# Expert phase of the MoE feed-forward: loops unrolled, all expert inputs kept in SBUF, deeper output ring

A Trainium2 kernel in raw Bass, reviewed for correctness before it was run.

## The reference

~~~python
import numpy as np
import jax
import jax.numpy as jnp
def _softmax(x, axis=-1):
    return jax.nn.softmax(x, axis=axis)
def _gelu(x):
    return jax.nn.gelu(x, approximate=True)
def _silu(x):
    return jax.nn.silu(x)
def _sigmoid(x):
    return jax.nn.sigmoid(x)
def _layernorm(x, axis=-1, eps=1e-05):
    m = jnp.mean(x, axis=axis, keepdims=True)
    v = jnp.var(x, axis=axis, keepdims=True)
    return (x - m) / jnp.sqrt(v + eps)
def _scatter_add(tgt, idx, src, axis=0):
    return tgt.at[idx].add(src)
def _segment_sum(src, seg, n):
    return jax.ops.segment_sum(src, seg, n)
kernel_name = 'mk_macaron_d1_jaxref_r4_a7f883'
def setup_inputs(seed: int=0):
    np.random.seed(seed)
    _w = jnp.asarray
    def _L0_attn_setup():
        import jax, jax.numpy as jnp
        import numpy as np
        HEADS = 16
        EPS = 1e-08
        def _attention(x, Wq, Wkv, Wo, heads=HEADS, causal=True, eps=EPS):
            B, N, D = x.shape
            dh = D // heads
            q = x @ Wq.T
            k, v = jnp.split(x @ Wkv.T, 2, axis=-1)
            def split_heads(t):
                return t.reshape(B, N, heads, dh).transpose(0, 2, 1, 3)
            q, k, v = map(split_heads, (q, k, v))
            q = q * dh ** (-0.5)
            sim = jnp.einsum('bhid,bhjd->bhij', q, k)
            mask_value = -jnp.finfo(sim.dtype).max
            if causal:
                causal_mask = jnp.triu(jnp.ones((N, N), dtype=bool), 1)
                sim = jnp.where(causal_mask, mask_value, sim)
            m = jax.lax.stop_gradient(jnp.max(sim, axis=-1, keepdims=True))
            e = jnp.exp(sim - m)
            num = jnp.einsum('bhij,bhjd->bhid', e, v)
            den = jnp.sum(e, axis=-1, keepdims=True) + eps
            out = num / den
            out = out.transpose(0, 2, 1, 3).reshape(B, N, D)
            return out @ Wo.T
        key = jax.random.key(seed)
        k0, k1, k2, k3 = jax.random.split(key, 4)
        B, N, D = (2, 512, 256)
        x = jax.random.normal(k0, (B, N, D), jnp.float32)
        Wq = jax.random.normal(k1, (D, D), jnp.float32) * 0.02
        Wkv = jax.random.normal(k2, (2 * D, D), jnp.float32) * 0.02
        Wo = jax.random.normal(k3, (D, D), jnp.float32) * 0.02
        return {'x': x, 'Wq': Wq, 'Wkv': Wkv, 'Wo': Wo}
    _L0_attn_in = _L0_attn_setup()
    def _L0_ffn_setup():
        import jax, jax.numpy as jnp
        import numpy as np
        H = 256
        E = 8
        B, S = (4, 512)
        key = jax.random.key(seed)
        k1, k2, k3, k4 = jax.random.split(key, 4)
        x = jax.random.normal(k1, (B, S, H), dtype=jnp.float32)
        wg = jax.random.normal(k2, (H, E), dtype=jnp.float32) * 0.02
        W = jax.random.normal(k3, (E, H, H), dtype=jnp.float32) * 0.02
        b = jax.random.normal(k4, (E, H), dtype=jnp.float32) * 0.02
        return {'x': x, 'wg': wg, 'W': W, 'b': b}
    _L0_ffn_in = _L0_ffn_setup()
    _d = {'L0_attn_x': _L0_attn_in['x'], 'L0_attn_Wq': _L0_attn_in['Wq'], 'L0_attn_Wkv': _L0_attn_in['Wkv'], 'L0_attn_Wo': _L0_attn_in['Wo'], 'L0_ffn_wg': _L0_ffn_in['wg'], 'L0_ffn_W': _L0_ffn_in['W'], 'L0_ffn_b': _L0_ffn_in['b']}
    _x0 = _d['L0_attn_x']
    _d['L0_attn_x'] = jax.random.normal(jax.random.fold_in(jax.random.key(seed), 1), (2, 2048, 256), dtype=_x0.dtype)
    del _x0
    return _d
def reference(L0_attn_x, L0_attn_Wq, L0_attn_Wkv, L0_attn_Wo, L0_ffn_wg, L0_ffn_W, L0_ffn_b):
    def _L0_attn_ref(x, Wq, Wkv, Wo):
        import jax, jax.numpy as jnp
        import numpy as np
        HEADS = 16
        EPS = 1e-08
        def _attention(x, Wq, Wkv, Wo, heads=HEADS, causal=True, eps=EPS):
            B, N, D = x.shape
            dh = D // heads
            q = x @ Wq.T
            k, v = jnp.split(x @ Wkv.T, 2, axis=-1)
            def split_heads(t):
                return t.reshape(B, N, heads, dh).transpose(0, 2, 1, 3)
            q, k, v = map(split_heads, (q, k, v))
            q = q * dh ** (-0.5)
            sim = jnp.einsum('bhid,bhjd->bhij', q, k)
            mask_value = -jnp.finfo(sim.dtype).max
            if causal:
                causal_mask = jnp.triu(jnp.ones((N, N), dtype=bool), 1)
                sim = jnp.where(causal_mask, mask_value, sim)
            m = jax.lax.stop_gradient(jnp.max(sim, axis=-1, keepdims=True))
            e = jnp.exp(sim - m)
            num = jnp.einsum('bhij,bhjd->bhid', e, v)
            den = jnp.sum(e, axis=-1, keepdims=True) + eps
            out = num / den
            out = out.transpose(0, 2, 1, 3).reshape(B, N, D)
            return out @ Wo.T
        return _attention(x, Wq, Wkv, Wo)
    def _L0_ffn_ref(x, wg, W, b):
        import jax, jax.numpy as jnp
        import numpy as np
        H = 256
        E = 8
        B, S = (4, 512)
        Bb, Ss, Hh = x.shape
        Ee = wg.shape[1]
        T = Bb * Ss
        C = T // Ee
        xt = x.reshape(T, Hh)
        logits = xt @ wg
        probs = jax.nn.softmax(logits, axis=-1)
        idx = jnp.argmax(probs, axis=-1)
        mask = jax.nn.one_hot(idx, Ee, dtype=xt.dtype)
        locations = jnp.cumsum(mask, axis=0) - mask
        mask = mask * (locations < C).astype(xt.dtype)
        gate = jnp.sum(probs * mask, axis=-1)
        loc_s = jnp.sum(locations * mask, axis=-1).astype(jnp.int32)
        loc_oh = jax.nn.one_hot(loc_s, C, dtype=xt.dtype)
        dispatch = mask[:, :, None] * loc_oh[:, None, :]
        combine = gate[:, None, None] * dispatch
        exp_in = jnp.einsum('tec,th->ech', dispatch, xt)
        exp_out = jnp.einsum('ech,efh->ecf', exp_in, W) + b[:, None, :]
        out = jnp.einsum('tec,ecf->tf', combine, exp_out)
        return out.reshape(Bb, Ss, Hh)
    x = L0_attn_x
    x = x + 0.5 * _L0_ffn_ref(_layernorm(x, axis=-1), L0_ffn_wg, L0_ffn_W, L0_ffn_b)
    x = x + _L0_attn_ref(_layernorm(x, axis=-1), L0_attn_Wq, L0_attn_Wkv, L0_attn_Wo)
    x = x + 0.5 * _L0_ffn_ref(_layernorm(x, axis=-1), L0_ffn_wg, L0_ffn_W, L0_ffn_b)
    return x
_drawn_inputs = setup_inputs
def setup_inputs(seed=0):
    import zlib
    import numpy as np
    out = dict(_drawn_inputs(seed))
    spreads = {}
    factors = {'L0_attn_Wq': 8.0, 'L0_attn_Wkv': 8.0, 'L0_attn_Wo': 8.0, 'L0_ffn_b': 8.0}
    for name, (base, spread) in spreads.items():
        noise = np.random.default_rng([zlib.crc32(name.encode()), seed]).standard_normal(out[name].shape)
        drawn = base * np.exp(spread * noise) if base else spread * noise
        out[name] = jnp.asarray(drawn.astype(out[name].dtype))
    for name, factor in factors.items():
        out[name] = (out[name] * factor).astype(out[name].dtype)
    return out
~~~

## The kernel before

This version passed the check below.

Parts that the change does not touch are left out, as marked.

~~~python
from contextlib import ExitStack
import concourse.bass as bass
from concourse import mybir
P = 128
BATCH, SEQ, D = 2, 2048, 256
HEADS, EXPERTS = 16, 8
DH = D // HEADS
TOKENS = BATCH * SEQ
TILES = TOKENS // P
CAP = TOKENS // EXPERTS
KC = D // P
BT = 4
BLOCK = BT * P
BLOCKS = TOKENS // BLOCK
LN_EPS = 1e-5
DEN_EPS = 1e-8
SCALE = DH ** -0.5
NEG = -3.0e38
GH = 4
GROUPS = BATCH * HEADS // GH
GF = GH * DH
PARTS = 3
ROWS = 6 * DH
AROWS = ROWS + PARTS
WIN = 512
WINS = SEQ // WIN
QT = SEQ // P
UNITS = [(w, kb) for w in range(WINS) for kb in range((w + 1) * WIN // P)]
NU = len(UNITS)
ERING = 4
CHUNKS = [(t, h, c, min(WIN, (t + 1) * P - c * WIN))
          for t in range(QT) for h in range(GH) for c in range(t // BT + 1)]
NC_ = len(CHUNKS)
EARLY_T = 12
EARLY_CHUNKS = sum(1 for c in CHUNKS if c[0] < EARLY_T)
RING = 3
AHEAD = 20
EARLY_JOB = 5
QROWS = [(0, 3, 0, False), (3, 2, 1, False), (5, 1, 2, False)]
KROWS = [(0, 3, 0, True), (3, 2, 0, True), (5, 1, 0, False)]
PROJECT_CHUNKS = [(4, 4, 4)] * 2 + [(5, 6, 7)] * 4
QDMAS = len(QROWS) + len(KROWS)
ROUNDS = 4
ROW = D + 2
NOBODY = 1 << 24
ALU = mybir.AluOpType
ACT = mybir.ActivationFunctionType
AX = mybir.AxisListType
F32 = mybir.dt.float32
BF16 = mybir.dt.bfloat16
I32 = mybir.dt.int32
ds = bass.ds
class Core:
    pass
def sems(nc, stack, *names):
    return [stack.enter_context(nc.semaphore(n)) for n in names]
def in_pairs(eng, count, body):
    for s in range(2):
        body(0, s)
    with eng.Fori(1, count // 2) as k:
        for s in range(2):
            body(k, s)
def wait_free(eng, sem, value):
    if not isinstance(value, int) or value:
        eng.wait_ge(sem, value)
def wait_alone(eng, sem, value, passed):
    eng.wait_ge(sem, value)
    eng.sem_inc(passed, 1)
def fill_slots(eng, m, xs, filled):
    per = P * (TILES // 4)
    for k in range(4):
        eng.dma_start(xs[k * per:(k + 1) * per, :].rearrange("(p a) d -> p (a d)", p=P),
                      m.empty[:, :, :].rearrange("p a d -> p (a d)")).then_inc(filled, 16)
def constants(nc, m, io):
    with ExitStack() as st:
        made, zeroed, ones_made = sems(nc, st, "c_made", "c_zeroed", "c_ones")
        block = st.enter_context(nc.Block())
        per = TILES // ROUNDS
        @block.sync
        def _(sp):
# ... lines 81 to 87 left out
        def _(dve):
            nc.vector.memset(m.empty[:, :, 0:D], 0.0).then_inc(zeroed, 1)
            nc.vector.memset(m.empty[:, :, D:ROW].bitcast(I32), NOBODY).then_inc(zeroed, 1)
            nc.vector.memset(m.ones_b[:, :], 1.0).then_inc(ones_made, 1)
            nc.vector.memset(m.neghalf[:, :], -0.5).then_inc(ones_made, 1)
        @block.gpsimd
        def _(pool):
            nc.gpsimd.memset(m.ident_f[:, :], 0.0).then_inc(made, 1)
            nc.gpsimd.memset(m.ident_b[:, :], 0.0).then_inc(made, 1)
            nc.gpsimd.memset(m.before[:, :], 1.0).then_inc(made, 1)
            nc.gpsimd.memset(m.maskneg[:, :], 0.0).then_inc(made, 1)
            pool.wait_ge(made, 4)
            nc.gpsimd.affine_select(out=m.ident_f[:, :], in_=m.ident_f[:, :], compare_op=ALU.not_equal, fill=1.0,
                                    base=0, pattern=[[-1, P]], channel_multiplier=1).then_inc(made, 1)
# ... lines 102 to 107 left out
            for e in range(EXPERTS):
                nc.gpsimd.memset(m.rank[:, :, e:e + 1], float(EXPERTS - e)).then_inc(made, 1)
class Moments:
    def __init__(self, nc, stack, tag, m, rounds):
        def sb(name, shape):
            return stack.enter_context(nc.sbuf_tensor(f"{tag}_{name}", shape, F32))
# ... lines 114 to 119 left out
    def vector(self, dve, r):
# ... lines 121 to 125 left out
        mean0, m20, mean1, m21 = (self.stats[:, at, n] for n in (1, 2, 4, 5))
        nc.vector.tensor_tensor(a, mean0, mean1, ALU.add).then_inc(self.sum_done, 1)
        nc.vector.tensor_tensor(b, mean0, mean1, ALU.subtract).then_inc(self.sum_done, 1)
        nc.vector.tensor_tensor(c, m20, m21, ALU.add).then_inc(self.sum_done, 1)
        dve.wait_ge(self.sum_done, 3 * r + 3)
        nc.vector.tensor_scalar(self.mean[:, at], a, 0.5, None, ALU.mult).then_inc(self.step, 1)
        nc.vector.scalar_tensor_tensor(out=d, in0=b, scalar=0.25, in1=b, op0=ALU.mult, op1=ALU.mult)\
            .then_inc(self.step, 1)
        dve.wait_ge(self.step, 3 * r + 2)
        nc.vector.scalar_tensor_tensor(out=a, in0=c, scalar=1.0 / D, in1=d, op0=ALU.mult, op1=ALU.add)\
            .then_inc(self.step, 1)
        dve.wait_ge(self.step, 3 * r + 3)
        nc.vector.tensor_scalar(self.var_eps[:, at], a, LN_EPS, None, ALU.add).then_inc(self.var_done, 1)
    def gpsimd(self, pool, r):
        at = slice(r * self.n, (r + 1) * self.n)
        pool.wait_ge(self.var_done, r + 1)
        self.nc.gpsimd.tensor_tensor(self.rstd[:, at], self.var_eps[:, at], self.m.neghalf[:, at], ALU.pow)\
            .then_inc(self.rstd_done, 1)
    def normalise(self, out, i):
        return self.nc.vector.tensor_scalar(out, self.m.X[:, ds(i, 1), :].rearrange("p o d -> p (o d)"),
                                            self.mean[:, ds(i, 1)], self.rstd[:, ds(i, 1)], ALU.subtract, ALU.mult)
def moe(nc, m, tag, layer, target, io):
    xs = m.XS[layer]
    RT = TILES // ROUNDS
    RE = RT * EXPERTS
    with ExitStack() as st:
        def sb(name, shape, dt):
            return st.enter_context(nc.sbuf_tensor(f"{tag}_{name}", shape, dt))
        def sem(*names):
            return sems(nc, st, *(f"{tag}_{n}" for n in names))
        mo = Moments(nc, st, tag, m, ROUNDS)
        rows = sb("rows", [P, TILES, ROW], F32)
        xt = sb("xt", [P, 2, 2, KC, BLOCK], F32)
        wg = sb("wg", [P, KC, EXPERTS], F32)
        z, ez, pick, ranked, at = (sb(n, [P, ROUNDS, RT, EXPERTS], F32) for n in ("z", "ez", "pick", "ranked", "at"))
        mask = sb("mask", [P, ROUNDS, RT, EXPERTS], BF16)
        before = sb("count", [P, ROUNDS + 1, EXPERTS], F32)
        lmax, se, gate, cm, loc, keep, locc, base, slotf, drop = (
            sb(n, [P, ROUNDS, RT], F32) for n in
            ("lmax", "se", "gate", "cm", "loc", "keep", "locc", "base", "slotf", "drop"))
        slot = sb("slot", [P, TILES], I32)
        weights = sb("we", [P, EXPERTS, KC, D], F32)
        bias = sb("be", [P, EXPERTS, D], F32)
        xe = sb("xe", [P, 2, BT, ROW], F32)
        marks = sb("marks", [P, 2, BT, 2], F32)
        xet = sb("xet", [P, 2, KC, BLOCK], F32)
        ye = sb("ye", [P, 2, BT, D], F32)
        xtp = st.enter_context(nc.psum_tensor(f"{tag}_xtp", [P, 2, KC, BLOCK], F32))
        pos = st.enter_context(nc.psum_tensor(f"{tag}_pos", [P, ROUNDS, P], F32))
        yp = st.enter_context(nc.psum_tensor(f"{tag}_yp", [P, 2, 2 * D], F32))
        lgp = st.enter_context(nc.psum_tensor(f"{tag}_lg", [P, 2 * D], F32))
        lg = [lgp[:, 0:RE], yp[:, 0, 0:RE]]
        (wg_loaded, counted, numbered, xn_ready, xtp_ready, xt_ready, lg_ready, chain, z_ready, ez_ready,
         mask_ready, pos_ready, slot_ready, scattered, w_loaded, xe_in0, xe_in1, xetp_ready, xet_ready, yp_ready,
         yp_read, ye_ready, marks_ready, added0, added1, x_stored, passed) = sem(
            "wg_loaded", "counted", "numbered", "xn_ready", "xtp_ready", "xt_ready", "lg_ready", "chain", "z_ready",
            "ez_ready", "mask_ready", "pos_ready", "slot_ready", "scattered", "w_loaded", "xe_in0", "xe_in1",
            "xetp_ready", "xet_ready", "yp_ready", "yp_read", "ye_ready", "marks_ready", "added0", "added1",
            "x_stored", "passed")
        xe_in, added = (xe_in0, xe_in1), (added0, added1)
        block = st.enter_context(nc.Block())
        @block.sync
        def _(sp):
            sp.dma_start(wg[:, :, :], io["wg"].rearrange("(c p) e -> p c e", p=P)).then_inc(wg_loaded, 16)
            if layer == 0:
                for r in range(ROUNDS):
                    sp.wait_ge(m.x_in[r], 16)
            sp.dma_start(target.rearrange("(i p) d -> p i d", p=P), m.X[:, :, :]).then_inc(x_stored, 16)
            sp.wait_ge(scattered, 16 * TILES)
            def step(k, s):
                wait_free(sp, xetp_ready, k * 2)
                wait_free(sp, marks_ready, k * 2)
                sp.dma_start(xe[:, s, :, :], xs[ds((k * 2 + s) * CAP, CAP), :].rearrange("(t p) d -> p t d", p=P))\
                    .then_inc(xe_in[s], 16)
            in_pairs(sp, EXPERTS, step)
        @block.vector
        def _(dve):
            steps = [0]
            def link(ins):
                steps[0] += 1
                ins.then_inc(chain, 1)
                dve.wait_ge(chain, steps[0])
            def normalise(r):
                dve.wait_ge(mo.rstd_done, r + 1)
                for i in range(r * RT, (r + 1) * RT):
                    mo.normalise(rows[:, i, 0:D], i).then_inc(xn_ready, 1)
            def wide(a, r):
                return a[:, r, :].unsqueeze(2).to_broadcast([P, RT, EXPERTS])
            def choose(r):
                dve.wait_ge(lg_ready, r + 1)
# ... lines 216 to 222 left out
                nc.vector.tensor_tensor(mask[:, r, :, :], ranked[:, r, :, :], wide(cm, r), ALU.is_equal)\
                    .then_inc(mask_ready, 1)
            def place(r):
                tiles = slice(r * RT, (r + 1) * RT)
                dve.wait_ge(ez_ready, r + 1)
                link(nc.vector.tensor_reduce(se[:, r, :], ez[:, r, :, :], AX.X, ALU.add))
                link(nc.vector.reciprocal(gate[:, r, :], se[:, r, :]))
                link(nc.vector.tensor_scalar(base[:, r, :], cm[:, r, :], -float(CAP), float(CAP * EXPERTS),
                                             ALU.mult, ALU.add))
                dve.wait_ge(pos_ready, r + 1)
                dve.wait_ge(mask_ready, r + 1)
                counts = pos[:, r, 0:RE].rearrange("p (i e) -> p i e", e=EXPERTS)
                link(nc.vector.tensor_tensor(at[:, r, :, :], counts,
# ... lines 236 to 246 left out
                nc.vector.tensor_tensor(slot[:, tiles], slotf[:, r, :], drop[:, r, :], ALU.add)\
                    .then_inc(slot_ready, 1)
            nc.vector.memset(before[:, 0, :], 0.0).then_inc(counted, 1)
            dve.wait_ge(counted, 1)
            def moments(r):
                if r < ROUNDS:
                    if layer == 0:
                        dve.wait_ge(m.x_in[r], 16)
                    mo.vector(dve, r)
            moments(0)
            moments(1)
            normalise(0)
            normalise(1)
            for r in range(ROUNDS):
                moments(r + 2)
                choose(r)
                if r + 2 < ROUNDS:
                    normalise(r + 2)
                place(r)
            dve.wait_ge(w_loaded, 32)
            def step(k, s):
                e = k * 2 + s
                dve.wait_ge(xe_in[s], k * 16 + 16)
                wait_free(dve, added[s], k * (16 * BT))
                nc.vector.tensor_copy(marks[:, s, :, :], xe[:, s, :, D:ROW]).then_inc(marks_ready, 1)
                for u in range(2):
                    dve.wait_ge(yp_ready, e * 2 + (u + 1))
                    pair = ye[:, s, 2 * u:2 * u + 2, :]
                    nc.vector.tensor_tensor(pair, yp[:, u, :].rearrange("p (t d) -> p t d", d=D),
                                            bias[:, ds(e, 1), :].to_broadcast([P, 2, D]), ALU.add).then_inc(yp_read, 1)
                    if u == 0:
                        dve.wait_ge(marks_ready, e + 1)
                    dve.wait_ge(yp_read, e * 2 + (u + 1))
                    for t in range(2 * u, 2 * u + 2):
                        nc.vector.tensor_scalar(ye[:, s, t, :], ye[:, s, t, :], marks[:, s, t, 1:2], None, ALU.mult)\
                            .then_inc(ye_ready, 1)
            in_pairs(dve, EXPERTS, step)
        @block.gpsimd
        def _(pool):
            nc.gpsimd.iota(rows[:, :, D].bitcast(I32), pattern=[[P, TILES]], base=0, channel_multiplier=1)\
                .then_inc(numbered, 1)
            pool.wait_ge(numbered, 1)
            def scatter(r):
                pool.wait_ge(slot_ready, r + 1)
                for i in range(r * RT, (r + 1) * RT):
                    nc.gpsimd.indirect_dma_start(
                        out=xs[:, :], out_offset=bass.IndirectOffsetOnAxis(ap=slot[:, i:i + 1], axis=0),
                        in_=rows[:, i, :], in_offset=None, bounds_check=TOKENS - 1,
                        oob_is_err=False).then_inc(scattered, 16)
            mo.gpsimd(pool, 0)
            mo.gpsimd(pool, 1)
            for r in range(ROUNDS):
                if r + 2 < ROUNDS:
                    mo.gpsimd(pool, r + 2)
                if r == 0:
                    pool.wait_ge(m.filled[layer], 16 * 4)
                scatter(r)
            pool.wait_ge(x_stored, 16)
            def step(k, s):
                for t in range(BT):
                    wait_alone(pool, ye_ready, (k * 2 + s) * BT + (t + 1), passed)
                    nc.gpsimd.indirect_dma_start(
                        out=target, out_offset=bass.IndirectOffsetOnAxis(ap=marks[:, s, t, 0:1].bitcast(I32), axis=0),
                        in_=ye[:, s, t, :], in_offset=None, bounds_check=TOKENS - 1, oob_is_err=False,
                        compute_op=ALU.add).then_inc(added[s], 16)
            in_pairs(pool, EXPERTS, step)
            for s in range(2):
                pool.wait_ge(added[s], EXPERTS // 2 * BT * 16)
        @block.scalar
        def _(act):
            act.dma_start(weights[:, :, :, :], io["w_t"].rearrange("e (c p) f -> p e c f", p=P)).then_inc(w_loaded, 16)
            act.dma_start(bias[:, :, :], io["b"].unsqueeze(0).to_broadcast([P, EXPERTS, D])).then_inc(w_loaded, 16)
            def exps(r):
                act.wait_ge(z_ready, r + 1)
                nc.scalar.activation(ez[:, r, :, :], z[:, r, :, :], ACT.Exp).then_inc(ez_ready, 1)
            for r in range(ROUNDS):
                if r:
                    exps(r - 1)
                for b in range(2):
                    act.wait_ge(xtp_ready, 2 * r + b + 1)
                    if r >= 2:
                        act.wait_ge(lg_ready, r - 1)
                    nc.scalar.activation(xt[:, r % 2, b, :, :], xtp[:, b, :, :], ACT.Copy).then_inc(xt_ready, 1)
            exps(ROUNDS - 1)
            if layer == 0:
                fill_slots(act, m, m.XS[1], m.filled[1])
            def step(k, s):
                act.wait_ge(xetp_ready, k * 2 + s + 1)
                wait_free(act, yp_ready, k * 4)
                nc.scalar.activation(xet[:, s, :, :], xtp[:, s, :, :], ACT.Copy).then_inc(xet_ready, 1)
            in_pairs(act, EXPERTS, step)
            if layer == 0:
                act.wait_ge(m.filled[1], 16 * 4)
        @block.tensor
        def _(pe):
            def turn(r):
                for b in range(2):
                    for t in range(BT):
                        i = 2 * BT * r + b * BT + t
                        if t == 0:
                            pe.wait_ge(xn_ready, i + BT)
                            if r:
                                pe.wait_ge(xt_ready, 2 * r - 1 + b)
                        for c in range(KC):
                            last = pe.transpose(xtp[:, b, c, t * P:(t + 1) * P], rows[:, i, c * P:(c + 1) * P],
                                                m.ident_f[:, :])
                    last.then_inc(xtp_ready, 1)
            def logits(r):
                for b in range(2):
                    pe.wait_ge(xt_ready, 2 * r + b + 1)
                    for t in range(BT):
                        i = b * BT + t
                        for c in range(KC):
                            last = pe.matmul(lg[r % 2][:, i * EXPERTS:(i + 1) * EXPERTS], xt[:, r % 2, b, c, t * P:(t + 1) * P],
                                             wg[:, c, :], start=(c == 0), stop=(c == KC - 1))
                last.then_inc(lg_ready, 1)
            def count(r):
                pe.wait_ge(mask_ready, r + 1)
                pe.matmul(pos[:, r, 0:RE], m.before[:, :], mask[:, r, :, :].rearrange("p i e -> p (i e)"),
                          start=True, stop=False)
# ... lines 367 to 369 left out
                              mask[:, r, i:i + 1, :].to_broadcast([P, later, EXPERTS]), start=False,
                              stop=(i == RT - 2))
                for i in range(RT):
                    last = pe.matmul(pos[:, r, RE:RE + EXPERTS], m.ones_b[:, :], mask[:, r, i, :], start=(i == 0),
                                     stop=(i == RT - 1))
                last.then_inc(pos_ready, 1)
            pe.wait_ge(wg_loaded, 16)
            for r in range(ROUNDS):
                turn(r)
                if r:
                    count(r - 1)
                logits(r)
            count(ROUNDS - 1)
            pe.wait_ge(w_loaded, 32)
            pe.wait_ge(xt_ready, 2 * ROUNDS)
            def turn_expert(k, s):
                pe.wait_ge(xe_in[s], k * 16 + 16)
                wait_free(pe, xet_ready, k * 2)
                for c in range(KC):
                    for t in range(BT):
                        last = pe.transpose(xtp[:, s, c, t * P:(t + 1) * P], xe[:, s, t, c * P:(c + 1) * P],
                                            m.ident_f[:, :])
                last.then_inc(xetp_ready, 1)
            def products(k, s):
                e = k * 2 + s
                pe.wait_ge(xet_ready, e + 1)
                for u in range(2):
                    if not isinstance(e, int) or e:
                        pe.wait_ge(yp_read, e * 2 + (u - 1))
                    for t in range(2):
                        for c in range(KC):
                            tok = (2 * u + t) * P
                            last = pe.matmul(yp[:, u, t * D:(t + 1) * D], xet[:, s, c, tok:tok + P],
                                             weights[:, ds(e, 1), c, :], start=(c == 0), stop=(c == KC - 1))
                    last.then_inc(yp_ready, 1)
            def pair(k, more):
                turn_expert(k, 1)
                products(k, 0)
                if more:
                    turn_expert(k + 1, 0)
                products(k, 1)
            turn_expert(0, 0)
            pair(0, True)
            with pe.Fori(1, EXPERTS // 2 - 1) as k:
                pair(k, True)
            pair(EXPERTS // 2 - 1, False)
def load_quarter(eng, m, b, hg, s, w):
    for buf, dram, rows in ((m.Q[s], m.QK[0], QROWS), (m.K[s], m.QK[1], KROWS)):
        for r0, n, part, successive in rows:
            src = dram[b * WINS + w, :, :].rearrange("(c g) t -> c g t", c=PARTS)[
                part:part + (n if successive else 1), ds(hg * GF, GF), :].rearrange("c (d h) t -> c d (h t)", h=GH)
            if n > 1 and not successive:
                src = src.to_broadcast([n, DH, GH * WIN])
            eng.dma_start(buf[r0 * DH:(r0 + n) * DH, w, :, :].rearrange("r h t -> r (h t)"), src)\
                .then_inc(m.quarter[s][w], 16)
def chunk_scores(pe, m, s, k, bank, visit):
    t, h, c, width = CHUNKS[k]
    w = t // BT
    if k == 0 or CHUNKS[k - 1][0] // BT != w:
        pe.wait_ge(m.quarter[s][w], visit * (16 * QDMAS))
    return pe.matmul(bank[:, 0:width], m.Q[s][0:ROWS, w, h, t % BT * P:(t % BT + 1) * P],
# ... lines 431 to 442 left out
def project(nc, m, io):
# ... lines 444 to 446 left out
    with ExitStack() as st:
        def sb(name, shape, dt):
            return st.enter_context(nc.sbuf_tensor(f"pr_{name}", shape, dt))
# ... lines 450 to 456 left out
        xtp = st.enter_context(nc.psum_tensor("pr_xtp", [P, KC, BLOCK], F32))
        qkp = [st.enter_context(nc.psum_tensor(f"pr_{n}p", [P, KC * BLOCK], F32)) for n in "qk"]
        vp = qkp[0][:, :].rearrange("p (t d) -> p t d", d=D)
        bank = [st.enter_context(nc.psum_tensor(f"pr_b{r}", [P, WIN], F32)) for r in range(2)]
# ... lines 461 to 476 left out
        def _(dve):
# ... lines 478 to 484 left out
            def split(j, n):
# ... lines 486 to 491 left out
                nc.vector.scalar_tensor_tensor(out=rest[:, s, n, :], in0=qkp[n][:, :], scalar=scale[n], in1=first,
                                               op0=ALU.mult, op1=ALU.subtract).then_inc(rest1[n], 1)
                maxima(1)
                dve.wait_ge(rest1[n], j + 1)
# ... lines 496 to 526 left out
        @block.gpsimd
        def _(pool):
            def third_parts(j):
                s = j % 2
                if j >= 2:
                    pool.wait_ge(stored[s], j // 2 * (dmas * 16))
                for n in range(2):
                    pool.wait_ge(part2[n], j + 1)
                    nc.gpsimd.tensor_tensor(parts[:, s, n, 2, :], rest[:, s, n, :], parts[:, s, n, 1, :], ALU.subtract)\
                        .then_inc(part3[n], 1)
            for r in range(2):
                mo.gpsimd(pool, r)
            for n, fill in enumerate([(m.part_max[s][:, :, :], NEG) for s in range(2)]
                                     + [(m.K[s][ROWS:AROWS, :, :, :], 1.0) for s in range(2)]
                                     + [(m.V[s][:, :, DH:2 * DH], 1.0) for s in range(2)]):
                if n:
                    pool.wait_ge(filled, n)
                else:
                    pool.wait_ge(mo.rstd_done, 2)
                nc.gpsimd.memset(*fill).then_inc(filled, 1)
                if n == 3:
                    pool.wait_ge(filled, 4)
                    mo.gpsimd(pool, 2)
                    third_parts(0)
# ... lines 551 to 554 left out
        @block.scalar
        def _(act):
            for n, name in enumerate(("wq_t", "wk_t", "wv_t")):
                act.dma_start(w[:, n, :, :], io[name].rearrange("(c p) f -> p c f", p=P)).then_inc(w_loaded, 16)
            def copy_turned(j):
                act.wait_ge(xtp_ready, j + 1)
                if j >= 2:
                    act.wait_ge(v_ready, j - 1)
                nc.scalar.activation(xt[:, j % 2, :, :], xtp[:, :, :], ACT.Copy).then_inc(xt_ready, 1)
            copy_turned(0)
            for j in range(BLOCKS):
                if j + 1 < BLOCKS:
                    copy_turned(j + 1)
                if j >= 2:
                    act.wait_ge(stored[j % 2], j // 2 * (dmas * 16))
                for n in range(2):
                    act.wait_ge(qk_ready[n], j + 1)
                    nc.scalar.activation(parts[:, j % 2, n, 0, :], qkp[n][:, :], ACT.Copy, scale=scale[n])\
                        .then_inc(part1[n], 1)
                act.wait_ge(v_ready, j + 1)
                nc.scalar.activation(vals[:, j % 2, :, :], vp[:, :, :], ACT.Copy).then_inc(v_out, 1)
        @block.tensor
        def _(pe):
            def turn(j):
                pe.wait_ge(xn_ready, j * BT + BT)
                for c in range(KC):
                    for t in range(BT):
                        last = pe.transpose(xtp[:, c, t * P:(t + 1) * P], ring[:, j % 2, t, c * P:(c + 1) * P],
                                            m.ident_f[:, :])
                last.then_inc(xtp_ready, 1)
            def maxima(j, place, turn, turns):
                n = after[j][place]
# ... lines 587 to 591 left out
            turn(0)
            pe.wait_ge(w_loaded, 16 * 3)
            for j in range(BLOCKS):
                s = j % 2
# ... lines 596 to 598 left out
                for n in range(2):
# ... lines 600 to 603 left out
                    for co in range(KC):
                        for c in range(KC):
                            last = pe.matmul(qkp[n][:, co * BLOCK:(co + 1) * BLOCK], w[:, n, c, co * P:(co + 1) * P],
                                             xt[:, s, c, :], start=(c == 0), stop=(c == KC - 1))
                            if (co, c) == (KC - 1, KC - 1):
                                last.then_inc(qk_ready[n], 1)
                            maxima(j, n, co * KC + c, KC * KC)
                pe.wait_ge(rest1[0], j + 1)
                for t in range(BT):
# ... lines 613 to 615 left out
                    if t == BT - 1:
                        last.then_inc(v_ready, 1)
                    maxima(j, 2, t, BT)
        @block.sync
# ... lines 620 to 639 left out
def attend(nc, m):
    with ExitStack() as st:
        def sb(name, shape, dt):
            return st.enter_context(nc.sbuf_tensor(f"at_{name}", shape, dt))
        def ps(name, shape, dt=F32):
            return st.enter_context(nc.psum_tensor(f"at_{name}", shape, dt))
# ... lines 646 to 663 left out
        DIAG = sum(1 for w, kb in UNITS if kb * P >= w * WIN)
# ... lines 665 to 674 left out
        SPLIT_LATE, SPLIT_EARLY = unit_of(("own", NC_ - 1)), unit_of(("next", EARLY_CHUNKS - 1))
# ... lines 676 to 679 left out
        PER_GROUP = sum(len(u) for u in jobs)
        BEFORE = 1 + AHEAD
# ... lines 682 to 698 left out
        def last_use(g, number):
# ... lines 700 to 704 left out
            return jobs_done(g, max(m for m in range(before) if m % RING == number) - before + 1)
        def groups(eng, body):
            body(0, 0, True)
            with eng.Fori(0, GROUPS // 2 - 1) as i:
# ... lines 709 to 711 left out
        LAST = sum(len(u) for u in listed(False))
# ... lines 713 to 715 left out
        def _(sp):
# ... lines 717 to 724 left out
            def max_rows_in(g, s, early):
# ... lines 726 to 728 left out
                if not isinstance(g, int) or g:
                    wait_alone(sp, rows_early if early else rows_late, per_group(g, 16), passed)
                wait_alone(sp, rows_ready, done, passed)
                sp.dma_start(dram.rearrange("c r x -> r c x"), max_rows[0:(w1 - w0) * GH * BT, :, :])\
                    .then_inc(rows_stored, 16)
                sp.wait_ge(rows_stored, done * 16)
                sp.dma_start(Q[s][ROWS:AROWS, w0:w1, :, :].rearrange("c w h t -> c (w h t)"),
                             dram.rearrange("c r x -> c (r x)")).then_inc(rows_early if early else rows_late, 16)
            def step(g, s, nxt, nb=None, nh=None):
                max_rows_in(g, s, False)
                if nxt:
# ... lines 740 to 753 left out
        @block.gpsimd
        def _(pool):
            def lay_values(g, s):
                wait_alone(pool, v_in, per_group(g, 16, 16), passed)
                nc.gpsimd.tensor_copy(V[s][:, :, 0:DH], v_raw[:, :, :].rearrange("p k (h d) -> p (k h) d", d=DH))\
                    .then_inc(v_laid, 1)
            def step(g, s, nxt):
                for n, (w, kb) in enumerate(UNITS):
# ... lines 762 to 764 left out
                    if off < 0:
                        continue
                    wait_alone(pool, exp_done, raised(g, 2 * NU, 2 * n + 2), passed)
                    tri = ex[n % ERING][:, :, off:off + P]
                    nc.gpsimd.affine_select(out=tri, in_=tri, compare_op=ALU.is_ge, fill=0.0, base=0,
# ... lines 770 to 772 left out
        @block.scalar
        def _(act):
            def window_out(g, w, job):
                act.wait_ge(pv_done, raised(g, NU, first_unit[w + 1] if w < WINS - 1 else NU))
                if job is not None:
                    act.wait_ge(job_ready, job)
                nc.scalar.activation(osb[:, :], sums[:, :], ACT.Copy).then_inc(o_out, 1)
            def step(g, s, nxt):
                def turned(w):
                    return jobs_done(g, number_of(nxt, ("window", w - 1)) + 1)
                for n, (w, kb) in enumerate(UNITS):
                    off = max(0, kb * P - w * WIN)
                    act.wait_ge(pv_done, raised(g, NU, n - ERING + 1))
                    for half in range(2):
                        act.wait_ge(scores_ready, per_group(g, 2 * NU, 2 * n + half + 1))
                        nc.scalar.activation(ex[n % ERING][:, 2 * half:2 * half + 2, off:WIN],
                                             score[half][:, :, off:WIN], ACT.Exp).then_inc(exp_done, 1)
# ... lines 790 to 798 left out
        def _(dve):
            def chunk(g, s, number, k):
                if on_diagonal(k):
                    if last_use(g, number) is not None:
                        dve.wait_ge(job_read, last_use(g, number))
                    wait_alone(dve, job_ready, jobs_done(g, number + 1), passed)
                else:
                    dve.wait_ge(job_ready, jobs_done(g, number + 1))
                chunk_maximum(nc, m, s, k, bank[number % RING], junk[:, number % RING, :]).then_inc(job_read, 1)
            def split(g, s, early, read, turned):
# ... lines 809 to 824 left out
                link(nc.vector.tensor_tensor(max_parts[:, 2, 0:n], left[:, 0:n], max_parts[:, 1, 0:n], ALU.subtract))
            def rows_out(g, number, early):
                n = GH * (EARLY_T if early else QT - EARLY_T)
                dve.wait_ge(job_ready, jobs_done(g, number + 1))
                if g is not None:
                    dve.wait_ge(rows_stored, per_group(g, 32, 32 if early else 16))
                nc.vector.tensor_copy(max_rows[0:n, :, :], bank[number % RING][0:n, 0:PARTS * P // 2].bitcast(BF16)
                                      .rearrange("r (c x) -> r c x", c=PARTS)).then_inc(rows_ready, 1)
                dve.wait_ge(rows_ready, 1 if g is None else per_group(g, 2, 3 if early else 2))
                dve.sem_inc(job_read, 1)
            def normalise(at, g, number, w):
# ... lines 836 to 838 left out
                nc.vector.tensor_scalar(den[:, 0, :], view[:, :, 1, 0:1].rearrange("p n f -> p (n f)"), DEN_EPS, None,
                                        ALU.add).then_inc(norm_step, 1)
                dve.wait_ge(norm_step, start + 1)
                nc.vector.reciprocal(den[:, 1, :], den[:, 0, :]).then_inc(norm_step, 1)
                dve.wait_ge(norm_step, start + 2)
                nc.vector.tensor_tensor(
                    m.AT[:, ds(g * QT + w * BT, BT), :].rearrange("p t (h d) -> p (t h) d", h=GH), view[:, :, 0, :],
                    den[:, 1, :].unsqueeze(2).to_broadcast([P, BT * GH, DH]), ALU.mult).then_inc(job_read, 1)
            def null_job(number):
                dve.wait_ge(job_ready, jobs_done(0, number + 1))
# ... lines 849 to 879 left out
        def _(pe):
# ... lines 881 to 886 left out
            def rows(g, number, early, split_count):
                n = GH * (EARLY_T if early else QT - EARLY_T)
                free(g, number)
                wait_alone(pe, max_step, split_count, passed)
                for c in range(PARTS):
                    last = pe.transpose(bank[number % RING][0:n, c * P // 2:(c + 1) * P // 2].bitcast(BF16),
                                        max_parts[:, c, 0:n], m.ident_b[:, :])
                last.then_inc(job_ready, 1)
            def window(at, g, number, w):
                free(at, number)
                pe.wait_ge(o_out, raised(g, WINS, w + 1))
                for t in range(BT):
                    last = pe.transpose(bank[number % RING][:, t * P:(t + 1) * P], osb[:, t * P:(t + 1) * P],
                                        m.ident_f[:, :])
                last.then_inc(job_ready, 1)
            def pv(g, s, n):
                w, kb = UNITS[n]
# ... lines 904 to 911 left out
                for h in range(GH):
                    last = pe.matmul(sums[32 * h:32 * h + 32, off:WIN], V[s][:, kb * GH + h, :],
                                     ex[n % ERING][:, h, off:WIN],
                                     start=(kb == 0), stop=(kb == (w + 1) * WIN // P - 1))
                last.then_inc(pv_done, 1)
            def null_job(number):
                pe.wait_ge(job_read, jobs_done(0, number))
# ... lines 919 to 970 left out
def output(nc, m, io):
    with ExitStack() as st:
        def sb(name, shape, dt):
            return st.enter_context(nc.sbuf_tensor(f"op_{name}", shape, dt))
# ... lines 975 to 977 left out
        atp = st.enter_context(nc.psum_tensor("op_atp", [P, 2, KC, BLOCK], F32))
        yp = st.enter_context(nc.psum_tensor("op_yp", [P, 2, BT, D], F32))
# ... lines 980 to 1033 left out
def build(nc, io):
    with ExitStack() as st:
        def sb(name, shape, dt, stack=st):
            return stack.enter_context(nc.sbuf_tensor(name, shape, dt))
        def dram(name, shape, dt):
            return nc.dram_tensor(name, shape, dt, kind="Internal").ap()
# ... lines 1040 to 1071 left out
def kernel(**inputs):
# ... lines 1073 to 1092 left out
    io = {n: nc.dram_tensor(n, a.shape, mybir.dt.from_np(a.dtype), kind="ExternalInput").ap()
          for n, a in arrays.items()}
    io["out"] = nc.dram_tensor("out", (TOKENS, D), F32, kind="ExternalOutput").ap()
# ... lines 1096 to 1099 left out
~~~

## The change

The expert phase of `moe` ran in pairs inside a runtime loop, with two slots each for expert inputs, row marks and outputs. The change unrolls the eight experts in Python and gives each its own `xe` buffer and load semaphore, so every expert's rows can be fetched once the scatter has landed. Token numbers and gates are read straight from `xe`, which removes the `marks` copy. A four-slot `ye` ring leaves more time for the accumulating stores, and the `xtp` and `xet` waits are reduced to what a two-slot ring needs.

~~~diff
--- before.py
+++ after.py
@@ -53,17 +53,8 @@
 class Core:
     pass
 def sems(nc, stack, *names):
     return [stack.enter_context(nc.semaphore(n)) for n in names]
-def in_pairs(eng, count, body):
-    for s in range(2):
-        body(0, s)
-    with eng.Fori(1, count // 2) as k:
-        for s in range(2):
-            body(k, s)
-def wait_free(eng, sem, value):
-    if not isinstance(value, int) or value:
-        eng.wait_ge(sem, value)
 def wait_alone(eng, sem, value, passed):
     eng.wait_ge(sem, value)
     eng.sem_inc(passed, 1)
 def fill_slots(eng, m, xs, filled):
@@ -146,8 +137,9 @@
                                             self.mean[:, ds(i, 1)], self.rstd[:, ds(i, 1)], ALU.subtract, ALU.mult)
 def moe(nc, m, tag, layer, target, io):
     xs = m.XS[layer]
     RT = TILES // ROUNDS
+    YRING = 4
     RE = RT * EXPERTS
     with ExitStack() as st:
         def sb(name, shape, dt):
             return st.enter_context(nc.sbuf_tensor(f"{tag}_{name}", shape, dt))
@@ -165,25 +157,24 @@
             ("lmax", "se", "gate", "cm", "loc", "keep", "locc", "base", "slotf", "drop"))
         slot = sb("slot", [P, TILES], I32)
         weights = sb("we", [P, EXPERTS, KC, D], F32)
         bias = sb("be", [P, EXPERTS, D], F32)
-        xe = sb("xe", [P, 2, BT, ROW], F32)
-        marks = sb("marks", [P, 2, BT, 2], F32)
+        xe = sb("xe", [P, EXPERTS, BT, ROW], F32)
         xet = sb("xet", [P, 2, KC, BLOCK], F32)
-        ye = sb("ye", [P, 2, BT, D], F32)
+        ye = sb("ye", [P, YRING, BT, D], F32)
         xtp = st.enter_context(nc.psum_tensor(f"{tag}_xtp", [P, 2, KC, BLOCK], F32))
         pos = st.enter_context(nc.psum_tensor(f"{tag}_pos", [P, ROUNDS, P], F32))
         yp = st.enter_context(nc.psum_tensor(f"{tag}_yp", [P, 2, 2 * D], F32))
         lgp = st.enter_context(nc.psum_tensor(f"{tag}_lg", [P, 2 * D], F32))
         lg = [lgp[:, 0:RE], yp[:, 0, 0:RE]]
         (wg_loaded, counted, numbered, xn_ready, xtp_ready, xt_ready, lg_ready, chain, z_ready, ez_ready,
-         mask_ready, pos_ready, slot_ready, scattered, w_loaded, xe_in0, xe_in1, xetp_ready, xet_ready, yp_ready,
-         yp_read, ye_ready, marks_ready, added0, added1, x_stored, passed) = sem(
+         mask_ready, pos_ready, slot_ready, scattered, w_loaded, xetp_ready, xet_ready, yp_ready,
+         yp_read, ye_ready, x_stored) = sem(
             "wg_loaded", "counted", "numbered", "xn_ready", "xtp_ready", "xt_ready", "lg_ready", "chain", "z_ready",
-            "ez_ready", "mask_ready", "pos_ready", "slot_ready", "scattered", "w_loaded", "xe_in0", "xe_in1",
-            "xetp_ready", "xet_ready", "yp_ready", "yp_read", "ye_ready", "marks_ready", "added0", "added1",
-            "x_stored", "passed")
-        xe_in, added = (xe_in0, xe_in1), (added0, added1)
+            "ez_ready", "mask_ready", "pos_ready", "slot_ready", "scattered", "w_loaded",
+            "xetp_ready", "xet_ready", "yp_ready", "yp_read", "ye_ready", "x_stored")
+        xe_in = sem(*(f"xe_in{e}" for e in range(EXPERTS)))
+        added = sem(*(f"added{n}" for n in range(YRING)))
         block = st.enter_context(nc.Block())
         @block.sync
         def _(sp):
             sp.dma_start(wg[:, :, :], io["wg"].rearrange("(c p) e -> p c e", p=P)).then_inc(wg_loaded, 16)
@@ -191,14 +182,11 @@
                 for r in range(ROUNDS):
                     sp.wait_ge(m.x_in[r], 16)
             sp.dma_start(target.rearrange("(i p) d -> p i d", p=P), m.X[:, :, :]).then_inc(x_stored, 16)
             sp.wait_ge(scattered, 16 * TILES)
-            def step(k, s):
-                wait_free(sp, xetp_ready, k * 2)
-                wait_free(sp, marks_ready, k * 2)
-                sp.dma_start(xe[:, s, :, :], xs[ds((k * 2 + s) * CAP, CAP), :].rearrange("(t p) d -> p t d", p=P))\
-                    .then_inc(xe_in[s], 16)
-            in_pairs(sp, EXPERTS, step)
+            for e in range(EXPERTS):
+                sp.dma_start(xe[:, e, :, :], xs[e * CAP:(e + 1) * CAP, :].rearrange("(t p) d -> p t d", p=P))\
+                    .then_inc(xe_in[e], 16)
         @block.vector
         def _(dve):
             steps = [0]
             def link(ins):
@@ -263,25 +251,22 @@
                 if r + 2 < ROUNDS:
                     normalise(r + 2)
                 place(r)
             dve.wait_ge(w_loaded, 32)
-            def step(k, s):
-                e = k * 2 + s
-                dve.wait_ge(xe_in[s], k * 16 + 16)
-                wait_free(dve, added[s], k * (16 * BT))
-                nc.vector.tensor_copy(marks[:, s, :, :], xe[:, s, :, D:ROW]).then_inc(marks_ready, 1)
+            for e in range(EXPERTS):
+                dve.wait_ge(xe_in[e], 16)
+                if e >= YRING:
+                    dve.wait_ge(added[e % YRING], e // YRING * (16 * BT))
                 for u in range(2):
                     dve.wait_ge(yp_ready, e * 2 + (u + 1))
-                    pair = ye[:, s, 2 * u:2 * u + 2, :]
+                    pair = ye[:, e % YRING, 2 * u:2 * u + 2, :]
                     nc.vector.tensor_tensor(pair, yp[:, u, :].rearrange("p (t d) -> p t d", d=D),
-                                            bias[:, ds(e, 1), :].to_broadcast([P, 2, D]), ALU.add).then_inc(yp_read, 1)
-                    if u == 0:
-                        dve.wait_ge(marks_ready, e + 1)
+                                            bias[:, e:e + 1, :].to_broadcast([P, 2, D]), ALU.add).then_inc(yp_read, 1)
                     dve.wait_ge(yp_read, e * 2 + (u + 1))
                     for t in range(2 * u, 2 * u + 2):
-                        nc.vector.tensor_scalar(ye[:, s, t, :], ye[:, s, t, :], marks[:, s, t, 1:2], None, ALU.mult)\
+                        rows_out = ye[:, e % YRING, t, :]
+                        nc.vector.tensor_scalar(rows_out, rows_out, xe[:, e, t, D + 1:D + 2], None, ALU.mult)\
                             .then_inc(ye_ready, 1)
-            in_pairs(dve, EXPERTS, step)
         @block.gpsimd
         def _(pool):
             nc.gpsimd.iota(rows[:, :, D].bitcast(I32), pattern=[[P, TILES]], base=0, channel_multiplier=1)\
                 .then_inc(numbered, 1)
@@ -301,18 +286,17 @@
                 if r == 0:
                     pool.wait_ge(m.filled[layer], 16 * 4)
                 scatter(r)
             pool.wait_ge(x_stored, 16)
-            def step(k, s):
+            for e in range(EXPERTS):
                 for t in range(BT):
-                    wait_alone(pool, ye_ready, (k * 2 + s) * BT + (t + 1), passed)
+                    pool.wait_ge(ye_ready, e * BT + t + 1)
                     nc.gpsimd.indirect_dma_start(
-                        out=target, out_offset=bass.IndirectOffsetOnAxis(ap=marks[:, s, t, 0:1].bitcast(I32), axis=0),
-                        in_=ye[:, s, t, :], in_offset=None, bounds_check=TOKENS - 1, oob_is_err=False,
-                        compute_op=ALU.add).then_inc(added[s], 16)
-            in_pairs(pool, EXPERTS, step)
-            for s in range(2):
-                pool.wait_ge(added[s], EXPERTS // 2 * BT * 16)
+                        out=target, out_offset=bass.IndirectOffsetOnAxis(ap=xe[:, e, t, D:D + 1].bitcast(I32), axis=0),
+                        in_=ye[:, e % YRING, t, :], in_offset=None, bounds_check=TOKENS - 1, oob_is_err=False,
+                        compute_op=ALU.add).then_inc(added[e % YRING], 16)
+            for n in range(YRING):
+                pool.wait_ge(added[n], EXPERTS // YRING * BT * 16)
         @block.scalar
         def _(act):
             act.dma_start(weights[:, :, :, :], io["w_t"].rearrange("e (c p) f -> p e c f", p=P)).then_inc(w_loaded, 16)
             act.dma_start(bias[:, :, :], io["b"].unsqueeze(0).to_broadcast([P, EXPERTS, D])).then_inc(w_loaded, 16)
@@ -329,13 +313,13 @@
                     nc.scalar.activation(xt[:, r % 2, b, :, :], xtp[:, b, :, :], ACT.Copy).then_inc(xt_ready, 1)
             exps(ROUNDS - 1)
             if layer == 0:
                 fill_slots(act, m, m.XS[1], m.filled[1])
-            def step(k, s):
-                act.wait_ge(xetp_ready, k * 2 + s + 1)
-                wait_free(act, yp_ready, k * 4)
-                nc.scalar.activation(xet[:, s, :, :], xtp[:, s, :, :], ACT.Copy).then_inc(xet_ready, 1)
-            in_pairs(act, EXPERTS, step)
+            for e in range(EXPERTS):
+                act.wait_ge(xetp_ready, e + 1)
+                if e >= 2:
+                    act.wait_ge(yp_ready, 2 * e - 2)
+                nc.scalar.activation(xet[:, e % 2, :, :], xtp[:, e % 2, :, :], ACT.Copy).then_inc(xet_ready, 1)
             if layer == 0:
                 act.wait_ge(m.filled[1], 16 * 4)
         @block.tensor
         def _(pe):
@@ -381,39 +365,30 @@
                 logits(r)
             count(ROUNDS - 1)
             pe.wait_ge(w_loaded, 32)
             pe.wait_ge(xt_ready, 2 * ROUNDS)
-            def turn_expert(k, s):
-                pe.wait_ge(xe_in[s], k * 16 + 16)
-                wait_free(pe, xet_ready, k * 2)
+            def turn_expert(e):
+                pe.wait_ge(xe_in[e], 16)
+                if e >= 2:
+                    pe.wait_ge(xet_ready, e - 1)
                 for c in range(KC):
                     for t in range(BT):
-                        last = pe.transpose(xtp[:, s, c, t * P:(t + 1) * P], xe[:, s, t, c * P:(c + 1) * P],
+                        last = pe.transpose(xtp[:, e % 2, c, t * P:(t + 1) * P], xe[:, e, t, c * P:(c + 1) * P],
                                             m.ident_f[:, :])
                 last.then_inc(xetp_ready, 1)
-            def products(k, s):
-                e = k * 2 + s
+            turn_expert(0)
+            for e in range(EXPERTS):
+                if e + 1 < EXPERTS:
+                    turn_expert(e + 1)
                 pe.wait_ge(xet_ready, e + 1)
                 for u in range(2):
-                    if not isinstance(e, int) or e:
+                    if e:
                         pe.wait_ge(yp_read, e * 2 + (u - 1))
-                    for t in range(2):
+                    for t in range(2 * u, 2 * u + 2):
                         for c in range(KC):
-                            tok = (2 * u + t) * P
-                            last = pe.matmul(yp[:, u, t * D:(t + 1) * D], xet[:, s, c, tok:tok + P],
-                                             weights[:, ds(e, 1), c, :], start=(c == 0), stop=(c == KC - 1))
+                            last = pe.matmul(yp[:, u, t % 2 * D:(t % 2 + 1) * D], xet[:, e % 2, c, t * P:(t + 1) * P],
+                                             weights[:, e, c, :], start=(c == 0), stop=(c == KC - 1))
                     last.then_inc(yp_ready, 1)
-            def pair(k, more):
-                turn_expert(k, 1)
-                products(k, 0)
-                if more:
-                    turn_expert(k + 1, 0)
-                products(k, 1)
-            turn_expert(0, 0)
-            pair(0, True)
-            with pe.Fori(1, EXPERTS // 2 - 1) as k:
-                pair(k, True)
-            pair(EXPERTS // 2 - 1, False)
 def load_quarter(eng, m, b, hg, s, w):
     for buf, dram, rows in ((m.Q[s], m.QK[0], QROWS), (m.K[s], m.QK[1], KROWS)):
         for r0, n, part, successive in rows:
             src = dram[b * WINS + w, :, :].rearrange("(c g) t -> c g t", c=PARTS)[
~~~

## The check

The check is the build for the chip, then a run in the instruction-level simulator with its race detector on. The run must end, and the outputs must be finite and agree with the reference within bounds. The ways it can end:

A. it passes
B. a data race: two accesses to the same memory (SBUF, PSUM or DRAM) that nothing orders, a PSUM bank conflict among them
C. a semaphore race: a wait that different increments can meet, or an increment or clear that is not ordered with a wait and can change what the wait sees
D. deadlock or hang: instructions wait on each other for ever, whether the build finds the cycle, the simulator stops, or the run times out
E. NaN or inf turns up in an output or on the way
F. wrong values: finite, but they differ from the reference by more than the check allows
G. a read of memory that was never written or still holds another tile's data, or an access out of bounds
H. the build refuses the kernel: no space, an operand or instruction that the hardware rules do not allow, or a check of the builder such as low-precision accumulation
I. the chip stops the program with an error

## The review, before the run

**`xe`.** It has eight slots, each written once by SP after `sp.wait_ge(scattered, 16 * TILES)`, which needs all 32 scatters. Each load raises its own `xe_in[e]` to 16. PE waits on it in `turn_expert`, and DVE waits on it before the first read for expert e. No slot is reused, so dropping the old `xetp_ready` and `marks_ready` waits on SP is sound.

Pool reads the offsets `xe[:, e, t, D:D + 1].bitcast(I32)` without waiting on `xe_in[e]`. Its order comes through DVE: the `xe_in[e]` wait precedes the `tensor_scalar` that raises `ye_ready`, and Pool waits for `e * BT + t + 1`. That chain is transitive and complete.

**`ye` ring.** Expert e uses slot e%4. For e = 4..7 DVE waits for `added[e % 4]` ≥ 64. Four DMAs at 16 make exactly 64. The next four on that semaphore cannot be issued until DVE has rewritten the slot, so no later increment can fill the count. The closing wait is 8//4·4·16 = 128 on each of four semaphores, which covers all 32 stores.

**`ye_ready` and `yp_read`.** DVE raises `ye_ready` four times per expert, and Pool's last wait is 7·4+3+1 = 32. The in-place scaling follows `dve.wait_ge(yp_read, e * 2 + (u + 1))`, so the sum has landed. The removed `marks_ready` wait guarded only the removed copy.

**`xtp`.** Each half is two banks. PE refills half e%2 after `xet_ready` ≥ e-1, meaning ACT has copied expert e-2. ACT may still be reading e-1, which is in the other half's banks. Experts 0 and 1 are covered by the older wait for `2 * ROUNDS` on `xt_ready`.

**`xet`.** ACT overwrites slot e%2 after `yp_ready` ≥ 2e-2. Products of e-2 end at 2(e-2)+2 = 2e-2. This is exact.

**`yp`.** PE writes (e,0) after `yp_read` ≥ 2e-1 and (e,1) after 2e. These are the counts DVE reaches after (e-1,0) and (e-1,1). DVE reads at `yp_ready` ≥ 2e+u+1. Each u is one 2 KiB bank. The second column group starts after the first has finished, so clearing the bank's bits loses nothing. The earlier use of `yp[:, 0]` for logits is closed by PE's `mask_ready` wait in the last `count`.

**Deadlock.** PE runs turn 0, turn 1, products 0, turn 2, products 1, and so on. Turn e+1 needs the copy of e-1. The copy of e+1 needs products of e-1, already issued by then. DVE's ring wait needs only stores four experts back. No cycle appears.

**Accumulating stores.** Up to 16 can now be in flight instead of eight. Each token sits in at most one slot, and empty slots carry `NOBODY`, which the bounds check drops, so no target row is named twice. The `x_stored` wait still comes first. The scatter already queues many indirect DMAs back to back.

**Constant waits.** `wait_alone` became a plain `wait_ge` before the indirect DMA. `scatter` already uses that form with constant values.

**Space.** `xe` grows from 8,256 to 33,024 bytes per partition and `ye` from 8,192 to 16,384. The visible `moe` tensors sum to about 139 KB. Moments, `X`, `empty` and the constants bring it to about 186 KB. The Trainium skill's SBUF page gives about 208 KiB usable. The attention buffers (Q, K and V come to about 82 KB) would not have fitted beside the old `moe` total, so they appear to live in a narrower scope.

**Build.** The 21 semaphore names match the 21 targets in order. Slices and broadcasts keep their shapes.

**Least trusted.** The left-out lines come first: a larger long-lived SBUF tensor in `build`, or a remaining call to the deleted `in_pairs` or `wait_free` (`output` also has two-slot buffers), would stop the build. Nothing shown points to either. `project` uses plain Python loops over blocks, and `attend` has its own `groups`.

Chances: A 82%, B 4%, C 1%, D 2%, E 1%, F 2%, G 1%, H 6%, I 1%.

Forecast: A

## The result

The version passed the check.

## Why

The version built, ran to its end with the race detector on, and matched the reference. The riskiest places are those where a wait was removed or weakened. No run with a single wait altered is shown, so every slip below is worked out from the code and not run.

**Expert inputs.** `xe` now has one slot per expert, and SP writes each slot once, after `sp.wait_ge(scattered, 16 * TILES)`. With no slot reused, nothing needs to hold SP back, so its old waits on `xetp_ready` and `marks_ready` could go.

The separate `xe_in[e]` semaphores matter because all eight loads may be in flight together. The Trainium skill's page "DMA: Bandwidth & Descriptors" says that part-completions of two DMAs sharing a semaphore can add up to a waited value before the first has landed. Two shared semaphores would have allowed that here.

**Offsets and gates.** Pool takes its row numbers from `xe[:, e, t, D:D + 1].bitcast(I32)` with no wait on the load. DVE waits for `xe_in[e]` first and raises `ye_ready` later, and Pool waits for `e * BT + t + 1`, so the order passes through DVE.

The offsets also stay unchanged while a store is in flight, because `xe[e]` is never rewritten. Had `xe` kept two slots, SP would also have needed a wait on `added` before reloading one. The old code got that protection from the `marks` copy and its wait.

**Output ring.** Expert e uses slot e % 4. For experts 4 to 7 DVE waits for `e // YRING * (16 * BT)`, which is 64, exactly four finished stores. The next four stores on that semaphore need DVE to have refilled the slot, so they cannot supply the count early. The closing waits ask for 128 on each of four semaphores, which covers 32 stores. A closing wait of 64 would not itself have covered the last four stores on each semaphore.

**`xtp` and `xet`.** PE refills a half of `xtp` after `pe.wait_ge(xet_ready, e - 1)`, when the copy of expert e-2 is done. ACT may still be copying expert e-1, but from the other half, which lies in other banks. PE's own order already gives this: it issues turn e after the products of e-2, which wait for the same count, so e-2 in that wait would change nothing.

ACT overwrites `xet` after `act.wait_ge(yp_ready, 2 * e - 2)`. Expert e-2 raises `yp_ready` to 2(e-2)+2, which is the same number. One less would not count the second pair of token tiles of expert e-2, though PE issues turn e after those products, its matmuls complete in program order, and ACT has already waited for turn e on `xetp_ready`.

**`yp`.** The waits `e * 2 + (u - 1)` equal DVE's count after it has read the same bank for the previous expert. The order of turns and products on PE is the same as in the old pairs, and the waits of this phase ask for no more than before, so no new cycle arises.

**Space.** The visible changes add 24,768 bytes for `xe` and 8,192 for `ye`, less 64 for `marks`: 32,896 per partition. The build accepted it. The exact total is not settled, because the allocations in `build` are left out. Whether the change made the kernel faster is not shown either.

That no token is stored twice rests on slot code that is mostly left out. The version before passed with that code, and the change does not touch it.

## On a chip

No run on a chip is shown. Up to 16 accumulating indirect stores can now wait on the Pool queue where eight could before, and the Trainium skill's page "Debugging Trainium Hangs" lists too many descriptors for the Pool queue's SBUF carveout as a cause of hangs; the simulator pass alone does not show how close this kernel comes to that limit.

## The review in hindsight

The forecast was right. The deciding step was to work each weakened wait out as a number and match it to a specific earlier expert: `xet_ready` ≥ e-1 to the copy of e-2, `yp_ready` ≥ 2e-2 to the products of e-2, and `added` ≥ 64 to four stores. The chain from `xe_in[e]` through DVE and `ye_ready` to Pool was the other necessary step, since Pool reads `xe` with no wait of its own.

One argument could have been fuller. "No slot is reused, so dropping the old `xetp_ready` and `marks_ready` waits on SP is sound" is correct, but it was not carried over to the Pool stores, whose offsets now come from `xe` while they are in flight. The same fact closes that question too, and the review did not say so. It also did not say why eight load semaphores are needed rather than two, nor that PE's own order already implies the `xet_ready` wait in `turn_expert`.

The doubts about space and about remaining calls to the deleted helpers concerned lines that are left out. The build settled both.

## What to carry to other kernels

When a change weakens a wait on a ring, write the awaited count as "the use of slot e minus depth is finished", and check it for the first trips as well as the general one. When a copy is removed and later stages read the original buffer, list every reader, including DMAs in flight that take their offsets from it, and check that the buffer is not rewritten before they finish. When several loads may be in flight together and each is waited for separately, give each its own semaphore.
